# A change to a kernel

A Trainium2 kernel in Tile. Each change is traced through the code before it is run; then its result is given, and at the end why.

## The inputs

From the reference program:

~~~python
kernel_name = 'mk_gps_d1_gnn_r8_e2eb9b'
~~~

The reference program's inputs, by name, type and shape:

~~~text
x: float32 [6250, 256]
src: int32 [106250]
dst: int32 [106250]
edge_attr_64: float32 [106250, 64]
L0_gnn_u: float32 [64, 128]
L0_gnn_W1: float32 [448, 512]
L0_gnn_b1: float32 [512]
L0_gnn_W2: float32 [512, 256]
L0_gnn_b2: float32 [256]
L0_mix_Wq: float32 [4, 256, 256]
L0_mix_Wk: float32 [4, 256, 256]
L0_mix_Wv: float32 [4, 256, 256]
L0_mix_Wo: float32 [4, 256, 256]
L0_mix_bo: float32 [4, 256]
L0_mix_ln1_g: float32 [4, 256]
L0_mix_ln1_b: float32 [4, 256]
L0_mix_W1: float32 [4, 256, 1024]
L0_mix_b1: float32 [4, 1024]
L0_mix_W2: float32 [4, 1024, 256]
L0_mix_b2: float32 [4, 256]
L0_mix_ln2_g: float32 [4, 256]
L0_mix_ln2_b: float32 [4, 256]
L0_ffn_router_w: float32 [32, 256]
L0_ffn_router_b: float32 [32]
L0_ffn_W1: float32 [32, 256, 64]
L0_ffn_b1: float32 [32, 64]
L0_ffn_W2: float32 [32, 64, 256]
L0_ffn_b2: float32 [32, 256]
~~~

## The kernel

This version passes the check below. Parts that the changes do not touch are left out, as marked.

~~~python
from contextlib import ExitStack
import numpy as np
import concourse.bass as bass
import concourse.tile as tile
from concourse import mybir
from concourse._compat import with_exitstack
from concourse.masks import make_identity
F32 = mybir.dt.float32
I32 = mybir.dt.int32
U32 = mybir.dt.uint32
AF = mybir.ActivationFunctionType
ALU = mybir.AluOpType
AX = mybir.AxisListType
PSUM = bass.MemoryType.PSUM
DRAM = bass.MemoryType.DRAM
P = 128
N = 6250
D = 256
E = 106250
DE = 64
NT = (N + P - 1) // P
NG = (N + 511) // 512
HEADS, DH = 8, 32
DEPTH = 4
FF = 1024
NHB = FF // P
GH = 512
NX = 32
XH = 64
EPS = 1e-5
QK_SCALE = DH ** -0.25
ET = (E + P - 1) // P
EB = 4
NEB = (ET + EB - 1) // EB
CB = 1
NTAB = 4
TROWS = 6400
TDUMP = NT * P
SLOTS = N // P + NX
XCAP = 50 * P
XCLEAR = 8 * P
NBIG = N // (XCLEAR + 1)
XROW = D + 3
XW = 2 * XH + D + 1
C_G1, C_B1, C_G2, C_B2 = 0, 8, 16, 24
C_F1 = 32
C_GB = 64
C_U = 68
NCOL = 69
@with_exitstack
def graph_layer_kernel(ctx, tc, x, src, srct, edge, cols, rows, rwt, gw1, gw2, wq, wk, wv, wo, w1, w2, xw, out):
    nc = tc.nc
    ctx.enter_context(tc.manual_schedule())
    dram = ctx.enter_context(tc.tile_pool(name="dram", bufs=1, space=DRAM))
    const = ctx.enter_context(tc.tile_pool(name="const", bufs=1))
    psum = ctx.enter_context(tc.tile_pool(name="psum", bufs=6, space=PSUM))
    def bank(dtype=F32):
        return psum.tile([P, 512], dtype, name="mm")
    def bank2():
        return psum.tile([P, 2, 512], F32, name="seg", bufs=2)
    ident = const.tile([P, P], F32, name="ident")
    make_identity(nc, ident)
    eps = const.tile([P, 1], F32, name="eps")
    nc.vector.memset(eps, EPS)
    col = const.tile([P, NCOL], F32, name="col")
    nc.sync.dma_start(out=col, in_=cols)
    lanes = const.tile([P, P], F32, name="lanes")
    nc.gpsimd.iota(lanes, pattern=[[1, P]], base=0, channel_multiplier=0, allow_small_or_imprecise_dtypes=True)
    first = const.tile([P, NX], F32, name="first")
    nc.gpsimd.iota(first, pattern=[[XCAP, NX]], base=0, channel_multiplier=0, allow_small_or_imprecise_dtypes=True)
    free = const.tile([P, NX], F32, name="free")
    spare = const.tile([1, 1], F32, name="spare")
    tabs = [dram.tile([TROWS, DE + 1], F32, name=f"tab{i}") for i in range(NTAB)]
    xtab = dram.tile([NX * XCAP, XROW], F32, name="xtab")
    def group(g):
        i0 = 4 * g
        n = min(4, NT - i0)
        r = min(P, N - i0 * P)
        return i0, n, r, i0 * P, min(512, N - i0 * P)
    def pairs(n):
        return [(j, min(2, n - j)) for j in range(0, n, 2)]
    def row_bcast(pool, i0, n, name):
        t = pool.tile([P, n], F32, name=name)
        nc.sync.dma_start(out=t, in_=rows[:, i0:i0 + n].to_broadcast([P, n]))
        return t
    def node_rows(t, i0, n, r):
        return t[i0 * P:i0 * P + (n - 1) * P + r, :].rearrange("(j p) d -> p j d", p=r)
    def layernorm(small, n, r, source, dest, keep=None):
        st = small.tile([P, 4, 6], F32, name="st")
        mv = small.tile([P, 4, 2], F32, name="mv")
        sd = small.tile([P, 4], F32, name="sd")
        rs = small.tile([P, 4], F32, name="rs")
        for j in range(n):
            nc.vector.bn_stats(out=st[:r, j, :], in_=source(j))
            nc.vector.bn_aggr(out=mv[:r, j, :], in_=st[:r, j, :])
        nc.scalar.activation(sd[:r, :n], mv[:r, :n, 1], AF.Sqrt, bias=eps[:r], scale=1.0)
        nc.vector.reciprocal(rs[:r, :n], sd[:r, :n])
        if keep is not None:
            nc.vector.tensor_copy(keep[:r, :n, 0], mv[:r, :n, 0])
            nc.vector.tensor_copy(keep[:r, :n, 1], rs[:r, :n])
        for j in range(n):
            nc.vector.tensor_scalar(out=dest(j), in0=source(j), scalar1=mv[:r, j, 0:1], scalar2=rs[:r, j:j + 1],
                                    op0=ALU.subtract, op1=ALU.mult)
    def transposed(hT, z, n, r, cnt, gcol=None, bcol=None):
        for k in range(2):
            ps = bank()
            for j in range(n):
                nc.tensor.transpose(ps[:, j * P:j * P + r], z[j][:r, k * P:(k + 1) * P], ident[:r, :r])
            if gcol is None:
                nc.scalar.copy(hT[:, k, :cnt], ps[:, :cnt])
            else:
                nc.scalar.activation(hT[:, k, :cnt], ps[:, :cnt], AF.Identity,
                                     bias=col[:, bcol + k:bcol + k + 1], scale=col[:, gcol + k:gcol + k + 1])
    with ExitStack() as body:
        small = body.enter_context(tc.tile_pool(name="small", bufs=3))
        state = body.enter_context(tc.tile_pool(name="state", bufs=1))
        wff = body.enter_context(tc.tile_pool(name="wff", bufs=1))
        ffp = body.enter_context(tc.tile_pool(name="ffp", bufs=1))
        X = state.tile([P, NT, D], F32, name="X")
        qT = state.tile([P, 2, N], F32, name="qT")
        M = state.tile([P, 2, D], F32, name="M")
        FFW, BO, B2 = {}, {}, {}
        def load_w1(l):
            FFW["w1", l] = wff.tile([P, 2, FF], F32, name="w1")
            nc.sync.dma_start(out=FFW["w1", l], in_=w1[l].rearrange("(k p) f -> p k f", p=P))
        def load_w2(l):
            FFW["w2", l] = wff.tile([P, NHB, D], F32, name="w2")
            nc.sync.dma_start(out=FFW["w2", l], in_=w2[l].rearrange("(k p) c -> p k c", p=P))
            B2[l] = row_bcast(wff, (DEPTH + l) * D, D, "b2")
        def load_wo(l):
            FFW["wo", l] = wff.tile([P, 2, D], F32, name="wo")
            nc.sync.dma_start(out=FFW["wo", l], in_=wo[l].rearrange("(k p) c -> p k c", p=P))
        def load_bo(l):
            BO[l] = row_bcast(wff, l * D, D, "bo")
        Z2, HT2 = {}, {}
        def attn_out(l, g):
            i0, n, r, t0, cnt = group(g)
            for j0, m in pairs(n):
                ps = bank().rearrange("p (j d) -> p j d", j=2)
                for j in range(m):
                    c0 = t0 + (j0 + j) * P
                    for k in range(2):
                        nc.tensor.matmul(ps[:r, j, :], qT[:, k, c0:c0 + r], M[:, k, :], start=(k == 0), stop=(k == 1))
                xs = X[:r, i0 + j0:i0 + j0 + m, :]
                nc.vector.tensor_tensor(out=xs, in0=ps[:r, :m, :], in1=xs, op=ALU.add)
                nc.vector.tensor_tensor(out=xs, in0=xs, in1=BO[l][:r].unsqueeze(1).to_broadcast([r, m, D]), op=ALU.add)
            z = [ffp.tile([P, D], F32, name="z2", bufs=4) for _ in range(n)]
            layernorm(small, n, r, lambda j: X[:r, i0 + j, :], lambda j: z[j][:r])
            Z2[g] = z
        def attn_out_t(l, g):
            i0, n, r, t0, cnt = group(g)
            HT2[g] = ffp.tile([P, 2, 512], F32, name="hT2")
            transposed(HT2[g], Z2.pop(g), n, r, cnt, C_G2 + 2 * l, C_B2 + 2 * l)
        HID = {}
        def ff_in(l, g):
            i0, n, r, t0, cnt = group(g)
            h, w = HT2.pop(g), FFW["w1", l]
            HID[g] = []
            for b in range(NHB):
                ps = bank()
                for k in range(2):
                    nc.tensor.matmul(ps[:, :cnt], w[:, k, b * P:(b + 1) * P], h[:, k, :cnt], start=(k == 0), stop=(k == 1))
                hid = ffp.tile([P, 512], F32, name="hid", bufs=NHB)
                c = C_F1 + l * NHB + b
                nc.scalar.activation(hid[:, :cnt], ps[:, :cnt], AF.Gelu, bias=col[:, c:c + 1], scale=1.0)
                HID[g].append(hid)
        def ff_out(l, g):
            i0, n, r, t0, cnt = group(g)
            hid, w = HID.pop(g), FFW["w2", l]
            for j0, m in pairs(n):
                ps = bank().rearrange("p (j d) -> p j d", j=2)
                for j in range(m):
                    c0 = (j0 + j) * P
                    for b in range(NHB):
                        nc.tensor.matmul(ps[:r, j, :], hid[b][:, c0:c0 + r], w[:, b, :], start=(b == 0), stop=(b == NHB - 1))
                xs = X[:r, i0 + j0:i0 + j0 + m, :]
                nc.vector.tensor_tensor(out=xs, in0=ps[:r, :m, :], in1=xs, op=ALU.add)
                nc.vector.tensor_tensor(out=xs, in0=xs, in1=B2[l][:r].unsqueeze(1).to_broadcast([r, m, D]), op=ALU.add)
        with ExitStack() as mix:
            wqp = mix.enter_context(tc.tile_pool(name="wqp", bufs=1))
            ap = mix.enter_context(tc.tile_pool(name="ap", bufs=1))
            ep = mix.enter_context(tc.tile_pool(name="ep", bufs=2))
            for g in range(NG):
                i0, n, r, t0, cnt = group(g)
                nc.sync.dma_start(out=X[:r, i0:i0 + n, :], in_=node_rows(x, i0, n, r))
                if g == 0:
                    WQ = {}
                    def load_wqkv(l):
                        t = wqp.tile([P, 2, 3 * D], F32, name="wqkv")
                        for i, w in enumerate((wq, wk, wv)):
                            nc.sync.dma_start(out=t[:, :, i * D:(i + 1) * D], in_=w[l].rearrange("(k p) c -> p k c", p=P))
                        WQ[l] = t
                    load_wqkv(0)
            srcd = ep.tile([P, ET], F32, name="srcd", bufs=1)
            srcf = ep.tile([P, ET], F32, name="srcf", bufs=1)
            nc.sync.dma_start(out=srcd.bitcast(I32), in_=src)
            nc.vector.tensor_copy(srcf, srcd.bitcast(I32))
            dumpi = ep.tile([P, 1], I32, name="dumpi", bufs=1)
            dump = ep.tile([P, 1], F32, name="dump", bufs=1)
# ... lines 200 to 202 left out
            expo = ep.tile([P, 1], F32, name="expo", bufs=1)
            wgt = ep.tile([P, 1], F32, name="wgt", bufs=1)
            twice = ep.tile([P, 1], F32, name="twice", bufs=1)
# ... lines 206 to 208 left out
            ebuf = [ep.tile([P, CB * EB, DE + 2], F32, name=f"edge{i}", bufs=1) for i in range(4)]
# ... lines 210 to 212 left out
            zero = ep.tile([P, 5 * (DE + 1)], F32, name="zero", bufs=1)
# ... lines 214 to 218 left out
            EDGE, ALL, EQ, SUM = {}, {}, {}, {}
            steps = {"load": 0, "match": 0, "sum": 0, "add": 0}
            def edge_load():
# ... lines 222 to 228 left out
                al = ep.tile([P, CB * EB, P], I32, name="all", bufs=2)
# ... lines 230 to 235 left out
            def edge_match():
                b = steps["match"]
                if b >= NEB:
                    return
                steps["match"] += 1
                t0 = b * EB
                m = min(EB, ET - t0)
                eq = ep.tile([P, EB, P], F32, name="eq")
                nc.vector.tensor_tensor(out=eq[:, :m], in0=ALL.pop(b)[:, :m],
                                        in1=srcf[:, t0:t0 + m].unsqueeze(2).to_broadcast([P, m, P]), op=ALU.is_equal)
                EQ[b] = (eq, m)
            def edge_sum():
# ... lines 248 to 253 left out
                ps = psum.tile([P, EB, DE + 2], F32, name="seg", bufs=2)
                for i in range(m):
                    nc.tensor.matmul(ps[:, i, :], eq[:, i, :], e[:, i, :], start=True, stop=True)
                s = ep.tile([P, EB, DE + 2], F32, name="s", bufs=4)
                nc.scalar.copy(s[:, :m], ps[:, :m])
                SUM[b] = (s, m)
            def edge_add():
# ... lines 261 to 266 left out
                a = ep.tile([P, EB], F32, name="a")
                nc.vector.scalar_tensor_tensor(out=a[:, :m], in0=s[:, :m, DE + 1], scalar=twice, in1=srcd[:, t0:t0 + m],
                                               op0=ALU.is_ge, op1=ALU.mult)
                row = ep.tile([P, EB], I32, name="row", bufs=4)
# ... lines 271 to 275 left out
            def edges():
                edge_add()
                edge_sum()
                if steps["match"] + 2 * CB > steps["load"]:
                    edge_load()
                edge_match()
# ... lines 282 to 285 left out
            def norm1(g):
                i0, n, r, t0, cnt = group(g)
                z = ap.tile([P, 4, D], F32, name="z1", bufs=2)
                layernorm(small, n, r, lambda j: X[:r, i0 + j, :], lambda j: z[:r, j, :])
                Z1[g] = z
            def norm1_t(l, g):
                i0, n, r, t0, cnt = group(g)
                HT1[g] = ap.tile([P, 2, 512], F32, name="hT1")
                transposed(HT1[g], [Z1[g][:, j, :] for j in range(n)], n, r, cnt, C_G1 + 2 * l, C_B1 + 2 * l)
            def qk(l, g):
# ... lines 296 to 298 left out
                gm = small.tile([P, 2], F32, name="gm")
# ... lines 300 to 307 left out
                if g:
                    mx = small.tile([P, 2], F32, name="mx")
                    nc.vector.tensor_tensor(out=mx, in0=gm, in1=ctxt["m"], op=ALU.max)
                    alpha = small.tile([P, 2], F32, name="alpha")
# ... lines 312 to 316 left out
                nb = small.tile([P, 2], F32, name="nb")
                nc.vector.tensor_scalar(out=nb, in0=mx, scalar1=-QK_SCALE, scalar2=None, op0=ALU.mult)
                ks = small.tile([P, 2], F32, name="ks")
                ek = []
                for b in range(2):
                    t = ap.tile([P, 512], F32, name="ek", bufs=2)
# ... lines 323 to 328 left out
                else:
                    ctxt["l"] = small.tile([P, 2], F32, name="l", bufs=2)
                    nc.vector.tensor_copy(ctxt["l"], ks)
                qs = []
                for j0, m in pairs(n):
# ... lines 334 to 339 left out
                    q = ap.tile([P, 2 * HEADS, DH], F32, name="q", bufs=2)
                    qp = ps[:r, :m * D].rearrange("p (h d) -> p h d", d=DH)
                    qm = small.tile([P, 2 * HEADS], F32, name="qm")
# ... lines 343 to 347 left out
                for q, mh in qs:
                    sm = small.tile([P, 2 * HEADS], F32, name="sm")
# ... lines 350 to 354 left out
            def context_t(g):
# ... lines 356 to 358 left out
                for b in range(2):
# ... lines 360 to 362 left out
                    t = ap.tile([P, 512], F32, name="kt", bufs=2)
# ... lines 364 to 372 left out
            def context(g):
# ... lines 374 to 380 left out
                if g == 0:
                    ctxt["C"] = ap.tile([P, 2, D], F32, name="C")
# ... lines 383 to 387 left out
            heads = ap.tile([P, P], F32, name="heads")
# ... lines 389 to 391 left out
            def context_out(l):
                rl = small.tile([P, 2], F32, name="rl")
                nc.vector.reciprocal(rl, ctxt["l"])
                C = ctxt["C"]
# ... lines 396 to 400 left out
                GT = ap.tile([P, 512], F32, name="kt", bufs=2).rearrange("p (k c) -> p k c", k=2)
# ... lines 402 to 409 left out
                CT = ap.tile([P, 2, P], F32, name="CT")
# ... lines 411 to 415 left out
            def start(g):
                i0, n, r, t0, cnt = group(g)
                layernorm(small, n, r, lambda j: X[:r, i0 + j, :], lambda j: X[:r, i0 + j, :])
                norm1(g)
# ... lines 420 to 435 left out
            def clear(e):
                nc.sync.dma_start(out=xtab[e * XCAP:e * XCAP + XCLEAR, :].rearrange("(p r) c -> p r c", p=P),
                                  in_=zero[:, :XROW].unsqueeze(1).to_broadcast([P, XCLEAR // P, XROW]))
            for l in range(DEPTH - 1):
# ... lines 440 to 445 left out
                for g in range(NG):
# ... lines 447 to 462 left out
                    norm1_t(l + 1, g)
                    if g + 2 < NG:
                        attn_out(l, g + 2)
                    elif g + 2 == NG:
                        load_bo(l + 1)
                    edges()
                    qk(l + 1, g)
                    edges()
                load_w2(l + 1)
                context_t(NG - 1)
                context(NG - 1)
            while steps["add"] < NEB:
                edges()
            l = DEPTH - 1
            context_out(l)
        with ExitStack() as gs:
            gw = gs.enter_context(tc.tile_pool(name="gw", bufs=1))
            gp = gs.enter_context(tc.tile_pool(name="gp", bufs=1))
            gwx = gw.tile([P, 2, GH], F32, name="gwx")
            gwe = gw.tile([DE, GH], F32, name="gwe")
            gwu = gw.tile([P, GH], F32, name="gwu")
            gwo = gw.tile([P, GH // P, D], F32, name="gwo")
# ... lines 485 to 487 left out
            nc.sync.dma_start(out=gwo, in_=gw2.rearrange("(k p) c -> p k c", p=P))
            gb2 = row_bcast(gw, 2 * DEPTH * D, D, "gb2")
            rb = row_bcast(gw, (2 * DEPTH + 1) * D, NX, "rb")
            rw = gw.tile([P, 2, NX], F32, name="rw")
            nc.sync.dma_start(out=rw, in_=rwt.rearrange("(k p) e -> p k e", p=P))
            gb1 = gw.tile([P, GH // P], F32, name="gb1")
            ps = bank()
            for b in range(GH // P):
                nc.tensor.matmul(ps[:, b:b + 1], gwu[:, b * P:(b + 1) * P], col[:, C_U:C_U + 1], start=True, stop=True)
            nc.vector.tensor_tensor(out=gb1, in0=ps[:, :GH // P], in1=col[:, C_GB:C_GB + GH // P], op=ALU.add)
            before = gw.tile([P, P], F32, name="before")
            nc.gpsimd.memset(before, 1.0)
            nc.gpsimd.affine_select(out=before, in_=before, compare_op=ALU.is_gt, fill=0.0, base=0,
                                    pattern=[[1, P]], channel_multiplier=-1)
            ones = gw.tile([P, P], F32, name="ones")
            nc.vector.memset(ones, 1.0)
            nc.vector.tensor_copy(free, first)
            down = gw.tile([P, NX], F32, name="down")
            nc.vector.tensor_scalar(out=down, in0=lanes[:, :NX], scalar1=-1.0, scalar2=float(NX), op0=ALU.mult, op1=ALU.add)
            number = gw.tile([P, NT], I32, name="number")
            nc.gpsimd.iota(number, pattern=[[P, NT]], base=0, channel_multiplier=1)
            XT, ZX, AGG, GHID, ROWS = {}, {}, {}, {}, {}
            def graph_load(g):
                i0, n, r, t0, cnt = group(g)
                xt = gp.tile([P, 4, D], F32, name="xt", bufs=2)
                nc.sync.dma_start(out=xt[:r, :n, :], in_=node_rows(x, i0, n, r))
                tb = gp.tile([P, NTAB, 4, DE + 1], F32, name="tb")
                for i in range(NTAB):
                    nc.sync.dma_start(out=tb[:r, i, :n, :], in_=node_rows(tabs[i], i0, n, r))
                XT[g] = (xt, tb)
            def graph_in(g):
                i0, n, r, t0, cnt = group(g)
                xt, tb = XT[g]
                zx = [gp.tile([P, D], F32, name="zx", bufs=4) for _ in range(n)]
                layernorm(small, n, r, lambda j: xt[:r, j, :], lambda j: zx[j][:r])
                nc.vector.tensor_tensor(out=tb[:r, 0:2, :n], in0=tb[:r, 0:2, :n], in1=tb[:r, 2:4, :n], op=ALU.add)
                nc.vector.tensor_tensor(out=tb[:r, 0, :n], in0=tb[:r, 0, :n], in1=tb[:r, 1, :n], op=ALU.add)
                rc = small.tile([P, 4], F32, name="rc")
                nc.vector.tensor_scalar(out=rc[:r, :n], in0=tb[:r, 0, :n, DE], scalar1=1.0, scalar2=None, op0=ALU.max)
                nc.vector.reciprocal(rc[:r, :n], rc[:r, :n])
                ag = gp.tile([P, 4, DE], F32, name="ag")
                nc.vector.tensor_tensor(out=ag[:r, :n], in0=tb[:r, 0, :n, :DE],
                                        in1=rc[:r, :n].unsqueeze(2).to_broadcast([r, n, DE]), op=ALU.mult)
                ZX[g], AGG[g] = zx, ag
            def graph_hidden(g):
                i0, n, r, t0, cnt = group(g)
                xT = gp.tile([P, 2, 512], F32, name="xT")
                transposed(xT, ZX.pop(g), n, r, cnt)
                ag = AGG.pop(g)
                ps = bank()
                for j in range(n):
                    nc.tensor.transpose(ps[:DE, j * P:j * P + r], ag[:r, j, :], ident[:r, :r])
                aT = gp.tile([DE, 512], F32, name="aT")
                nc.vector.tensor_copy(aT[:, :cnt], ps[:DE, :cnt])
                GHID[g] = []
                for b in range(GH // P):
                    ps = bank()
                    for k in range(2):
                        nc.tensor.matmul(ps[:, :cnt], gwx[:, k, b * P:(b + 1) * P], xT[:, k, :cnt], start=(k == 0), stop=False)
                    nc.tensor.matmul(ps[:, :cnt], gwe[:, b * P:(b + 1) * P], aT[:, :cnt], start=False, stop=True)
                    h = gp.tile([P, 512], F32, name="gh", bufs=GH // P)
                    nc.scalar.activation(h[:, :cnt], ps[:, :cnt], AF.Relu, bias=gb1[:, b:b + 1], scale=1.0)
                    GHID[g].append(h)
            def graph_out(g):
                i0, n, r, t0, cnt = group(g)
                xt, _ = XT.pop(g)
                h = GHID.pop(g)
                rows = gp.tile([P, 4, XROW], F32, name="rows", bufs=1)
                for j0, m in pairs(n):
                    ps = bank().rearrange("p (j d) -> p j d", j=2)
                    for j in range(m):
                        c0 = (j0 + j) * P
                        for b in range(GH // P):
                            nc.tensor.matmul(ps[:r, j, :], h[b][:, c0:c0 + r], gwo[:, b, :], start=(b == 0), stop=(b == GH // P - 1))
                    xs = X[:r, i0 + j0:i0 + j0 + m, :]
                    nc.vector.tensor_tensor(out=xs, in0=ps[:r, :m, :], in1=xs, op=ALU.add)
                    nc.vector.tensor_tensor(out=xs, in0=xs, in1=gb2[:r].unsqueeze(1).to_broadcast([r, m, D]), op=ALU.add)
                    nc.vector.tensor_tensor(out=rows[:r, j0:j0 + m, :D], in0=xs, in1=xt[:r, j0:j0 + m, :], op=ALU.add)
                nc.vector.tensor_copy(rows[:r, :n, D].bitcast(I32), number[:r, i0:i0 + n])
                z = gp.tile([P, 4, D], F32, name="z3")
                layernorm(small, n, r, lambda j: rows[:r, j, :D], lambda j: z[:r, j, :], keep=rows[:, :, D + 1:])
                ROWS[g] = rows, z
            def route(g):
                i0, n, r, t0, cnt = group(g)
                rows, z = ROWS.pop(g)
                zT = gp.tile([P, 2, 512], F32, name="zT")
                transposed(zT, [z[:, j, :] for j in range(n)], n, r, cnt)
                ps = bank()[:, :n * NX].rearrange("p (j e) -> p j e", e=NX)
                for j in range(n):
                    for k in range(2):
                        nc.tensor.matmul(ps[:r, j, :], zT[:, k, j * P:j * P + r], rw[:, k, :], start=(k == 0), stop=(k == 1))
                def per_node(a):
                    return a[:r, :n].unsqueeze(2).to_broadcast([r, n, NX])
                def per_expert(a):
                    return a[:r].unsqueeze(1).to_broadcast([r, n, NX])
                lg = gp.tile([P, 4, NX], F32, name="lg")
                best = small.tile([P, 4], F32, name="best")
                nc.vector.tensor_tensor(out=lg[:r, :n], in0=ps[:r], in1=per_expert(rb), op=ALU.add)
                nc.vector.tensor_reduce(out=best[:r, :n], in_=lg[:r, :n], axis=AX.X, op=ALU.max)
                nc.vector.tensor_tensor(out=lg[:r, :n], in0=lg[:r, :n], in1=per_node(best), op=ALU.is_equal)
                nc.vector.tensor_tensor(out=lg[:r, :n], in0=lg[:r, :n], in1=per_expert(down), op=ALU.mult)
                nc.vector.tensor_reduce(out=best[:r, :n], in_=lg[:r, :n], axis=AX.X, op=ALU.max)
                oh = gp.tile([P, 4, NX], F32, name="oh")
                nc.vector.tensor_tensor(out=oh[:r, :n], in0=per_expert(down), in1=per_node(best), op=ALU.is_equal)
                ps = bank()[:, :n * NX].rearrange("p (j e) -> p j e", e=NX)
                tot = bank()[:, :NX]
                nc.tensor.matmul(ps[:r], before[:r, :r], oh[:r, :n], start=True, stop=True)
                for j in range(n - 1):
                    nc.tensor.matmul(ps[:r, j + 1:], ones[:r, :r], oh[:r, j:j + 1].to_broadcast([r, n - 1 - j, NX]),
                                     start=False, stop=True, skip_group_check=True)
                for j in range(n):
                    nc.tensor.matmul(tot, ones[:r, :], oh[:r, j], start=(j == 0), stop=(j == n - 1))
                nc.vector.tensor_tensor(out=lg[:r, :n], in0=ps[:r], in1=per_expert(free), op=ALU.add)
                nc.vector.tensor_tensor(out=free, in0=tot, in1=free, op=ALU.add)
                nc.vector.tensor_tensor(out=lg[:r, :n], in0=lg[:r, :n], in1=oh[:r, :n], op=ALU.mult)
                nc.vector.tensor_reduce(out=best[:r, :n], in_=lg[:r, :n], axis=AX.X, op=ALU.add)
                to = small.tile([P, 4], I32, name="to")
                nc.vector.tensor_copy(to[:r, :n], best[:r, :n])
                for j in range(n):
                    st = nc.gpsimd.indirect_dma_start(
                        out=xtab, out_offset=bass.IndirectOffsetOnAxis(ap=to[:r, j:j + 1], axis=0),
                        in_=rows[:r, j, :], in_offset=None)
                    tc.declare_no_dep(st.ins, group="xtab", reason="rows of other nodes")
                    tc.add_to_no_dep_group("xtab", st.ins)
                    nc.gpsimd.memset(spare, 0.0)
            attn_out(l, 0)
            attn_out_t(l, 0)
            graph_load(0)
            attn_out(l, 1)
            for g in range(NG):
                ff_in(l, g)
                graph_in(g)
                if g + 1 < NG:
                    attn_out_t(l, g + 1)
                if g:
                    graph_out(g - 1)
                if g + 1 < NG:
                    graph_load(g + 1)
                ff_out(l, g)
                if g + 2 < NG:
                    attn_out(l, g + 2)
                graph_hidden(g)
                if g:
                    route(g - 1)
            graph_out(NG - 1)
            route(NG - 1)
    mp = ctx.enter_context(tc.tile_pool(name="mp", bufs=1))
    ld = ctx.enter_context(tc.tile_pool(name="ld", bufs=8))
    hbuf = [mp.tile([P, P], F32, name=f"xh{i}") for i in range(3)]
# ... lines 637 to 639 left out
    mine = mp.tile([P, 1], F32, name="mine")
    nc.gpsimd.iota(mine, pattern=[[0, 1]], base=0, channel_multiplier=1, allow_small_or_imprecise_dtypes=True)
    tok = mp.tile([P, SLOTS], I32, name="tok")
    nc.gpsimd.iota(tok, pattern=[[0, SLOTS]], base=N, channel_multiplier=0)
    G, ZT, HX = {}, {}, {}
    def expert_weights(s):
        w = ld.tile([P, XW], F32, name="w")
        if s < NX:
            nc.sync.dma_start(out=w, in_=xw[s])
        else:
            e = nc.sync.value_load(of[s - NX:s - NX + 1, 0:1], min_val=0, max_val=NX - 1)
            nc.sync.dma_start(out=w, in_=xw[bass.ds(e, 1), :, :].rearrange("o p c -> (o p) c"))
        G[s] = w
    def expert_load(s):
        xg = ld.tile([P, XROW], F32, name="xg")
        if s < NX:
            nc.sync.dma_start(out=xg, in_=xtab[s * XCAP:s * XCAP + P, :])
        else:
            a = nc.sync.value_load(of[s - NX:s - NX + 1, 1:2], min_val=0, max_val=NX * XCAP - P)
            nc.sync.dma_start(out=xg, in_=xtab[bass.ds(a, P), :])
        G[s] = (xg, G[s])
    ahead = 6
    for s in range(ahead):
        expert_weights(s)
        expert_load(s)
    count = mp.tile([P, NX], F32, name="count")
    nc.vector.tensor_tensor(out=count, in0=free, in1=first, op=ALU.subtract)
    more_i = mp.tile([P, NX], I32, name="more_i")
    nc.vector.tensor_scalar(out=more_i, in0=count, scalar1=float(P - 1), scalar2=None, op0=ALU.add)
    nc.vector.tensor_scalar(out=more_i, in0=more_i, scalar1=7, scalar2=None, op0=ALU.arith_shift_right)
    more = mp.tile([P, NX], F32, name="more")
    nc.vector.tensor_scalar(out=more, in0=more_i, scalar1=-1.0, scalar2=0.0, op0=ALU.add, op1=ALU.max)
    ends = mp.tile([P, NX], F32, name="ends")
    one_row = mp.tile([P, NX], F32, name="one_row")
    nc.vector.memset(one_row, 1.0)
    nc.vector.tensor_tensor_scan(out=ends, data0=one_row, data1=more, initial=0.0, op0=ALU.mult, op1=ALU.add)
    which = mp.tile([P, 1], F32, name="which")
    sel = mp.tile([P, NX], F32, name="sel")
    nc.vector.tensor_scalar(out=sel, in0=ends, scalar1=mine, scalar2=None, op0=ALU.is_le)
    nc.vector.tensor_reduce(out=which, in_=sel, axis=AX.X, op=ALU.add)
    nc.vector.tensor_scalar(out=which, in0=which, scalar1=float(NX - 1), scalar2=None, op0=ALU.min)
    nc.vector.tensor_scalar(out=sel, in0=lanes[:, :NX], scalar1=which, scalar2=None, op0=ALU.is_equal)
    skip = mp.tile([P, NX], F32, name="skip")
    nc.vector.tensor_tensor(out=skip, in0=ends, in1=more, op=ALU.subtract)
    at = mp.tile([P, 4], F32, name="at")
    nc.vector.tensor_tensor(out=skip, in0=skip, in1=sel, op=ALU.mult)
    nc.vector.tensor_reduce(out=at[:, 0:1], in_=skip, axis=AX.X, op=ALU.add)
    nc.vector.tensor_tensor(out=at[:, 0:1], in0=mine, in1=at[:, 0:1], op=ALU.subtract)
    nc.vector.tensor_scalar(out=at[:, 0:1], in0=at[:, 0:1], scalar1=1.0, scalar2=float(P), op0=ALU.add, op1=ALU.mult)
    nc.vector.tensor_tensor(out=sel, in0=sel, in1=count, op=ALU.mult)
    nc.vector.tensor_reduce(out=at[:, 2:3], in_=sel, axis=AX.X, op=ALU.add)
    nc.vector.tensor_tensor(out=at[:, 2:3], in0=at[:, 2:3], in1=at[:, 0:1], op=ALU.subtract)
    nc.vector.scalar_tensor_tensor(out=at[:, 1:2], in0=at[:, 2:3], scalar=0.0, in1=at[:, 0:1], op0=ALU.is_gt, op1=ALU.mult)
    of = mp.tile([P, 2], I32, name="of")
    nc.vector.tensor_copy(of[:, 0:1], which)
    nc.vector.scalar_tensor_tensor(out=of[:, 1:2], in0=which, scalar=float(XCAP), in1=at[:, 1:2], op0=ALU.mult, op1=ALU.add)
    big = mp.tile([P, NX], F32, name="big")
    nth = mp.tile([P, NX], F32, name="nth")
    nc.vector.tensor_scalar(out=big, in0=count, scalar1=float(XCLEAR), scalar2=None, op0=ALU.is_gt)
    nc.vector.tensor_tensor_scan(out=nth, data0=one_row, data1=big, initial=0.0, op0=ALU.mult, op1=ALU.add)
    each = mp.tile([P, NBIG, NX], F32, name="each")
    part = mp.tile([P, NBIG, NX], F32, name="part")
    full = [P, NBIG, NX]
    nc.vector.tensor_tensor(out=each, in0=nth.unsqueeze(1).to_broadcast(full),
                            in1=lanes[:, 1:NBIG + 1].unsqueeze(2).to_broadcast(full), op=ALU.is_equal)
    nc.vector.tensor_tensor(out=each, in0=each, in1=big.unsqueeze(1).to_broadcast(full), op=ALU.mult)
    own = mp.tile([P, NBIG], F32, name="own")
    row = mp.tile([P, NBIG], F32, name="row")
    nc.vector.tensor_tensor(out=part, in0=each, in1=count.unsqueeze(1).to_broadcast(full), op=ALU.mult)
    nc.vector.tensor_reduce(out=own, in_=part, axis=AX.X, op=ALU.add)
    nc.vector.tensor_tensor(out=part, in0=each, in1=free.unsqueeze(1).to_broadcast(full), op=ALU.mult)
    nc.vector.tensor_reduce(out=row, in_=part, axis=AX.X, op=ALU.add)
    rest = mp.tile([P, NBIG], I32, name="rest")
    nc.vector.tensor_scalar(out=rest, in0=own, scalar1=-1.0, scalar2=None, op0=ALU.mult)
    nc.vector.tensor_scalar(out=rest, in0=rest, scalar1=P - 1, scalar2=None, op0=ALU.bitwise_and)
    nc.vector.tensor_scalar(out=own, in0=rest, scalar1=mine, scalar2=float(1 << 21), op0=ALU.is_le, op1=ALU.mult)
    nc.vector.tensor_tensor(out=row, in0=row, in1=own, op=ALU.add)
    blank = mp.tile([P, XROW], F32, name="blank")
    nc.vector.memset(blank, 0.0)
    rows_i = mp.tile([P, NBIG], I32, name="rows_i")
    nc.vector.tensor_scalar(out=rows_i, in0=row, scalar1=mine, scalar2=None, op0=ALU.add)
    for k in range(NBIG):
        nc.gpsimd.indirect_dma_start(out=xtab, out_offset=bass.IndirectOffsetOnAxis(ap=rows_i[:, k:k + 1], axis=0),
                                     in_=blank, in_offset=None, bounds_check=NX * XCAP - 1, oob_is_err=False)
    ps = bank()
    nc.tensor.transpose(ps[:, :SLOTS - NX], at[:SLOTS - NX, 2:3].to_broadcast([SLOTS - NX, P]), ident[:SLOTS - NX, :SLOTS - NX])
    used = mp.tile([P, SLOTS], I32, name="used")
    nc.vector.tensor_scalar(out=used[:, :NX], in0=count, scalar1=mine, scalar2=None, op0=ALU.is_gt)
    nc.vector.tensor_scalar(out=used[:, NX:], in0=ps[:, :SLOTS - NX], scalar1=mine, scalar2=None, op0=ALU.is_gt)
    def expert_t(s):
        xg, w = G[s]
        z = ld.tile([P, D], F32, name="z", bufs=4)
        nc.vector.tensor_scalar(out=z, in0=xg[:, :D], scalar1=xg[:, D + 1:D + 2], scalar2=xg[:, D + 2:D + 3],
                                op0=ALU.subtract, op1=ALU.mult)
        zv = z.rearrange("p (c k) -> p c k", k=2)
        ps = bank()
        for k in range(2):
            nc.tensor.transpose(ps[:, k * P:(k + 1) * P], zv[:, :, k], ident)
        ZT[s] = zT = ld.tile([P, 2, P], F32, name="zT", bufs=4)
        nc.scalar.copy(zT, ps[:, :2 * P].rearrange("p (k c) -> p k c", k=2))
        nc.vector.copy_predicated(out=tok[:, s:s + 1], mask=used[:, s:s + 1], data=xg[:, D:D + 1].bitcast(I32))
    def expert_hidden(s):
        xg, w = G[s]
        zT = ZT.pop(s)
        ps = bank()
        for k in range(2):
            nc.tensor.matmul(ps[:XH, :P], w[:, k * XH:(k + 1) * XH], zT[:, k, :], start=(k == 0), stop=(k == 1))
        h = hbuf[s % 3]
        nc.scalar.activation(h[:XH, :], ps[:XH, :P], AF.Relu, bias=w[:XH, XW - 1:], scale=1.0)
        HX[s] = h
    def expert_out(s):
        xg, w = G.pop(s)
        h = HX.pop(s)
        ps = bank()
        nc.tensor.matmul(ps[:, :D], h, w[:, 2 * XH:2 * XH + D], start=True, stop=True)
        o = ld.tile([P, D], F32, name="o", bufs=4)
        nc.vector.scalar_tensor_tensor(out=o, in0=ps[:, :D], scalar=0.0, in1=xg[:, :D], op0=ALU.max, op1=ALU.add)
        st = nc.gpsimd.indirect_dma_start(out=out, out_offset=bass.IndirectOffsetOnAxis(ap=tok[:, s:s + 1], axis=0),
                                          in_=o, in_offset=None, bounds_check=N - 1, oob_is_err=False)
        tc.declare_no_dep(st.ins, group="out", reason="rows of other nodes")
        tc.add_to_no_dep_group("out", st.ins)
        nc.gpsimd.memset(spare, 0.0)
    for s in range(SLOTS + 2):
        if s + ahead < SLOTS:
            expert_weights(s + ahead)
            expert_load(s + ahead)
        if s >= 2:
            expert_out(s - 2)
        if 1 <= s < SLOTS + 1:
            expert_hidden(s - 1)
        if s < SLOTS:
            expert_t(s)
def _laid_out(i):
    src = np.concatenate([i["src"], np.full(P * ET - E, N, i["src"].dtype)]).reshape(P, ET)
    edge = i["edge_attr_64"]
    edge = np.concatenate([edge, np.zeros((P * ET - E, DE), edge.dtype)]).reshape(P, ET, DE)
    def cols(a):
        return np.asarray(a).reshape(-1, P).T
    col = np.concatenate([cols(i[f"L0_mix_{n}"]) for n in ("ln1_g", "ln1_b", "ln2_g", "ln2_b", "b1")]
                         + [cols(i["L0_gnn_b1"]), cols(i["L0_gnn_u"][0])], axis=1)
    row = np.concatenate([np.asarray(i[n]).reshape(-1)
                          for n in ("L0_mix_bo", "L0_mix_b2", "L0_gnn_b2", "L0_ffn_router_b")])[None]
    b1 = np.asarray(i["L0_ffn_b1"])
    xw2 = np.concatenate([i["L0_ffn_W2"], i["L0_ffn_b2"][:, None, :]], axis=1)
    xw2 = np.concatenate([xw2, np.concatenate([b1, np.zeros((NX, 1), b1.dtype)], axis=1)[:, :, None]], axis=2)
    xw2 = np.concatenate([xw2, np.zeros((NX, P - XH - 1, D + 1), b1.dtype)], axis=1)
    xw = np.concatenate([np.asarray(i["L0_ffn_W1"]).reshape(NX, P, 2 * XH), xw2], axis=2)
    return {
        "x": i["x"], "src": src, "srct": src.T.reshape(1, -1), "edge": edge, "cols": col, "rows": row, "rwt": np.asarray(i["L0_ffn_router_w"]).T,
        "gw1": i["L0_gnn_W1"], "gw2": i["L0_gnn_W2"], "wq": i["L0_mix_Wq"], "wk": i["L0_mix_Wk"], "wv": i["L0_mix_Wv"],
        "wo": i["L0_mix_Wo"], "w1": i["L0_mix_W1"], "w2": i["L0_mix_W2"], "xw": xw,
    }
def kernel(**inputs):
    import concourse.bacc as bacc
    from concourse.bass_utils import run_bass_kernel_spmd
    nc = bacc.Bacc("TRN2", target_bir_lowering=False, num_devices=1)
    arrays, args = {}, []
    for name, a in _laid_out(inputs).items():
        a = np.ascontiguousarray(a)
        arrays[f"in_{name}"] = a
        args.append(nc.dram_tensor(f"in_{name}", a.shape, mybir.dt.from_np(a.dtype), kind="ExternalInput").ap())
    args.append(nc.dram_tensor("out_x", (N, D), F32, kind="ExternalOutput").ap())
    with tile.TileContext(nc) as tc:
        graph_layer_kernel(tc, *args)
    r = run_bass_kernel_spmd(nc, [arrays], core_ids=[0])
    return r.results[0]["out_x"]
~~~

## The check

Each version is built for the chip and then run in the instruction-level simulator with its race detector on. The run must end, and the outputs must be finite and agree with the reference within bounds. A version can fail by a data race, a semaphore race, a deadlock, NaN or inf, wrong values, a read of memory that it has not written, or a refusal by the build. The simulator fills memory that was never written with NaN and refuses most reads of bytes that still belong to an earlier tile. Tile gives a tile its slot at its first write; tiles of one tag take their slots in the order in which the code first writes them, while other ready work may be reordered; a deadlock over slots is found when the kernel is built.

## Change 1, to the kernel above

~~~diff
--- before.py
+++ after.py
@@ -7,6 +7,7 @@
 from concourse.masks import make_identity
 F32 = mybir.dt.float32
 I32 = mybir.dt.int32
+BF16 = mybir.dt.bfloat16
 U32 = mybir.dt.uint32
 AF = mybir.ActivationFunctionType
 ALU = mybir.AluOpType
@@ -495,18 +496,18 @@
             for b in range(GH // P):
                 nc.tensor.matmul(ps[:, b:b + 1], gwu[:, b * P:(b + 1) * P], col[:, C_U:C_U + 1], start=True, stop=True)
             nc.vector.tensor_tensor(out=gb1, in0=ps[:, :GH // P], in1=col[:, C_GB:C_GB + GH // P], op=ALU.add)
-            before = gw.tile([P, P], F32, name="before")
+            before = gw.tile([P, P], BF16, name="before")
             nc.gpsimd.memset(before, 1.0)
             nc.gpsimd.affine_select(out=before, in_=before, compare_op=ALU.is_gt, fill=0.0, base=0,
                                     pattern=[[1, P]], channel_multiplier=-1)
-            ones = gw.tile([P, P], F32, name="ones")
+            ones = gw.tile([P, P], BF16, name="ones")
             nc.vector.memset(ones, 1.0)
             nc.vector.tensor_copy(free, first)
             down = gw.tile([P, NX], F32, name="down")
             nc.vector.tensor_scalar(out=down, in0=lanes[:, :NX], scalar1=-1.0, scalar2=float(NX), op0=ALU.mult, op1=ALU.add)
             number = gw.tile([P, NT], I32, name="number")
             nc.gpsimd.iota(number, pattern=[[P, NT]], base=0, channel_multiplier=1)
-            XT, ZX, AGG, GHID, ROWS = {}, {}, {}, {}, {}
+            XT, ZX, AGG, GT, GHID, ROWS, OH = {}, {}, {}, {}, {}, {}, {}
             def graph_load(g):
                 i0, n, r, t0, cnt = group(g)
                 xt = gp.tile([P, 4, D], F32, name="xt", bufs=2)
@@ -529,7 +530,7 @@
                 nc.vector.tensor_tensor(out=ag[:r, :n], in0=tb[:r, 0, :n, :DE],
                                         in1=rc[:r, :n].unsqueeze(2).to_broadcast([r, n, DE]), op=ALU.mult)
                 ZX[g], AGG[g] = zx, ag
-            def graph_hidden(g):
+            def graph_hidden_t(g):
                 i0, n, r, t0, cnt = group(g)
                 xT = gp.tile([P, 2, 512], F32, name="xT")
                 transposed(xT, ZX.pop(g), n, r, cnt)
@@ -539,6 +540,10 @@
                     nc.tensor.transpose(ps[:DE, j * P:j * P + r], ag[:r, j, :], ident[:r, :r])
                 aT = gp.tile([DE, 512], F32, name="aT")
                 nc.vector.tensor_copy(aT[:, :cnt], ps[:DE, :cnt])
+                GT[g] = xT, aT
+            def graph_hidden(g):
+                i0, n, r, t0, cnt = group(g)
+                xT, aT = GT.pop(g)
                 GHID[g] = []
                 for b in range(GH // P):
                     ps = bank()
@@ -567,9 +572,11 @@
                 z = gp.tile([P, 4, D], F32, name="z3")
                 layernorm(small, n, r, lambda j: rows[:r, j, :D], lambda j: z[:r, j, :], keep=rows[:, :, D + 1:])
                 ROWS[g] = rows, z
-            def route(g):
-                i0, n, r, t0, cnt = group(g)
-                rows, z = ROWS.pop(g)
+            def per_expert(r, n, a):
+                return a[:r].unsqueeze(1).to_broadcast([r, n, NX])
+            def choose(g):
+                i0, n, r, t0, cnt = group(g)
+                rows, z = ROWS[g]
                 zT = gp.tile([P, 2, 512], F32, name="zT")
                 transposed(zT, [z[:, j, :] for j in range(n)], n, r, cnt)
                 ps = bank()[:, :n * NX].rearrange("p (j e) -> p j e", e=NX)
@@ -578,17 +585,20 @@
                         nc.tensor.matmul(ps[:r, j, :], zT[:, k, j * P:j * P + r], rw[:, k, :], start=(k == 0), stop=(k == 1))
                 def per_node(a):
                     return a[:r, :n].unsqueeze(2).to_broadcast([r, n, NX])
-                def per_expert(a):
-                    return a[:r].unsqueeze(1).to_broadcast([r, n, NX])
                 lg = gp.tile([P, 4, NX], F32, name="lg")
                 best = small.tile([P, 4], F32, name="best")
-                nc.vector.tensor_tensor(out=lg[:r, :n], in0=ps[:r], in1=per_expert(rb), op=ALU.add)
+                nc.vector.tensor_tensor(out=lg[:r, :n], in0=ps[:r], in1=per_expert(r, n, rb), op=ALU.add)
                 nc.vector.tensor_reduce(out=best[:r, :n], in_=lg[:r, :n], axis=AX.X, op=ALU.max)
                 nc.vector.tensor_tensor(out=lg[:r, :n], in0=lg[:r, :n], in1=per_node(best), op=ALU.is_equal)
-                nc.vector.tensor_tensor(out=lg[:r, :n], in0=lg[:r, :n], in1=per_expert(down), op=ALU.mult)
+                nc.vector.tensor_tensor(out=lg[:r, :n], in0=lg[:r, :n], in1=per_expert(r, n, down), op=ALU.mult)
                 nc.vector.tensor_reduce(out=best[:r, :n], in_=lg[:r, :n], axis=AX.X, op=ALU.max)
-                oh = gp.tile([P, 4, NX], F32, name="oh")
-                nc.vector.tensor_tensor(out=oh[:r, :n], in0=per_expert(down), in1=per_node(best), op=ALU.is_equal)
+                oh = gp.tile([P, 4, NX], BF16, name="oh")
+                nc.vector.tensor_tensor(out=oh[:r, :n], in0=per_expert(r, n, down), in1=per_node(best), op=ALU.is_equal)
+                OH[g] = oh, lg, best
+            def route(g):
+                i0, n, r, t0, cnt = group(g)
+                rows, z = ROWS.pop(g)
+                oh, lg, best = OH.pop(g)
                 ps = bank()[:, :n * NX].rearrange("p (j e) -> p j e", e=NX)
                 tot = bank()[:, :NX]
                 nc.tensor.matmul(ps[:r], before[:r, :r], oh[:r, :n], start=True, stop=True)
@@ -597,7 +607,7 @@
                                      start=False, stop=True, skip_group_check=True)
                 for j in range(n):
                     nc.tensor.matmul(tot, ones[:r, :], oh[:r, j], start=(j == 0), stop=(j == n - 1))
-                nc.vector.tensor_tensor(out=lg[:r, :n], in0=ps[:r], in1=per_expert(free), op=ALU.add)
+                nc.vector.tensor_tensor(out=lg[:r, :n], in0=ps[:r], in1=per_expert(r, n, free), op=ALU.add)
                 nc.vector.tensor_tensor(out=free, in0=tot, in1=free, op=ALU.add)
                 nc.vector.tensor_tensor(out=lg[:r, :n], in0=lg[:r, :n], in1=oh[:r, :n], op=ALU.mult)
                 nc.vector.tensor_reduce(out=best[:r, :n], in_=lg[:r, :n], axis=AX.X, op=ALU.add)
@@ -610,10 +620,10 @@
                     tc.declare_no_dep(st.ins, group="xtab", reason="rows of other nodes")
                     tc.add_to_no_dep_group("xtab", st.ins)
                     nc.gpsimd.memset(spare, 0.0)
+            graph_load(0)
             attn_out(l, 0)
+            attn_out(l, 1)
             attn_out_t(l, 0)
-            graph_load(0)
-            attn_out(l, 1)
             for g in range(NG):
                 ff_in(l, g)
                 graph_in(g)
@@ -621,15 +631,20 @@
                     attn_out_t(l, g + 1)
                 if g:
                     graph_out(g - 1)
+                graph_hidden_t(g)
                 if g + 1 < NG:
                     graph_load(g + 1)
                 ff_out(l, g)
+                if g:
+                    choose(g - 1)
                 if g + 2 < NG:
                     attn_out(l, g + 2)
                 graph_hidden(g)
+                if g + 1 == NG:
+                    graph_out(g)
                 if g:
                     route(g - 1)
-            graph_out(NG - 1)
+            choose(NG - 1)
             route(NG - 1)
     mp = ctx.enter_context(tc.tile_pool(name="mp", bufs=1))
     ld = ctx.enter_context(tc.tile_pool(name="ld", bufs=8))
@@ -641,7 +656,7 @@
     nc.gpsimd.iota(mine, pattern=[[0, 1]], base=0, channel_multiplier=1, allow_small_or_imprecise_dtypes=True)
     tok = mp.tile([P, SLOTS], I32, name="tok")
     nc.gpsimd.iota(tok, pattern=[[0, SLOTS]], base=N, channel_multiplier=0)
-    G, ZT, HX = {}, {}, {}
+    G, Z, ZT, HX = {}, {}, {}, {}
     def expert_weights(s):
         w = ld.tile([P, XW], F32, name="w")
         if s < NX:
@@ -693,51 +708,54 @@
     of = mp.tile([P, 2], I32, name="of")
     nc.vector.tensor_copy(of[:, 0:1], which)
     nc.vector.scalar_tensor_tensor(out=of[:, 1:2], in0=which, scalar=float(XCAP), in1=at[:, 1:2], op0=ALU.mult, op1=ALU.add)
-    big = mp.tile([P, NX], F32, name="big")
-    nth = mp.tile([P, NX], F32, name="nth")
-    nc.vector.tensor_scalar(out=big, in0=count, scalar1=float(XCLEAR), scalar2=None, op0=ALU.is_gt)
-    nc.vector.tensor_tensor_scan(out=nth, data0=one_row, data1=big, initial=0.0, op0=ALU.mult, op1=ALU.add)
-    each = mp.tile([P, NBIG, NX], F32, name="each")
-    part = mp.tile([P, NBIG, NX], F32, name="part")
-    full = [P, NBIG, NX]
-    nc.vector.tensor_tensor(out=each, in0=nth.unsqueeze(1).to_broadcast(full),
-                            in1=lanes[:, 1:NBIG + 1].unsqueeze(2).to_broadcast(full), op=ALU.is_equal)
-    nc.vector.tensor_tensor(out=each, in0=each, in1=big.unsqueeze(1).to_broadcast(full), op=ALU.mult)
-    own = mp.tile([P, NBIG], F32, name="own")
-    row = mp.tile([P, NBIG], F32, name="row")
-    nc.vector.tensor_tensor(out=part, in0=each, in1=count.unsqueeze(1).to_broadcast(full), op=ALU.mult)
-    nc.vector.tensor_reduce(out=own, in_=part, axis=AX.X, op=ALU.add)
-    nc.vector.tensor_tensor(out=part, in0=each, in1=free.unsqueeze(1).to_broadcast(full), op=ALU.mult)
-    nc.vector.tensor_reduce(out=row, in_=part, axis=AX.X, op=ALU.add)
-    rest = mp.tile([P, NBIG], I32, name="rest")
-    nc.vector.tensor_scalar(out=rest, in0=own, scalar1=-1.0, scalar2=None, op0=ALU.mult)
-    nc.vector.tensor_scalar(out=rest, in0=rest, scalar1=P - 1, scalar2=None, op0=ALU.bitwise_and)
-    nc.vector.tensor_scalar(out=own, in0=rest, scalar1=mine, scalar2=float(1 << 21), op0=ALU.is_le, op1=ALU.mult)
-    nc.vector.tensor_tensor(out=row, in0=row, in1=own, op=ALU.add)
-    blank = mp.tile([P, XROW], F32, name="blank")
-    nc.vector.memset(blank, 0.0)
-    rows_i = mp.tile([P, NBIG], I32, name="rows_i")
-    nc.vector.tensor_scalar(out=rows_i, in0=row, scalar1=mine, scalar2=None, op0=ALU.add)
-    for k in range(NBIG):
-        nc.gpsimd.indirect_dma_start(out=xtab, out_offset=bass.IndirectOffsetOnAxis(ap=rows_i[:, k:k + 1], axis=0),
-                                     in_=blank, in_offset=None, bounds_check=NX * XCAP - 1, oob_is_err=False)
-    ps = bank()
-    nc.tensor.transpose(ps[:, :SLOTS - NX], at[:SLOTS - NX, 2:3].to_broadcast([SLOTS - NX, P]), ident[:SLOTS - NX, :SLOTS - NX])
     used = mp.tile([P, SLOTS], I32, name="used")
     nc.vector.tensor_scalar(out=used[:, :NX], in0=count, scalar1=mine, scalar2=None, op0=ALU.is_gt)
-    nc.vector.tensor_scalar(out=used[:, NX:], in0=ps[:, :SLOTS - NX], scalar1=mine, scalar2=None, op0=ALU.is_gt)
-    def expert_t(s):
+    def other_rows():
+        big = mp.tile([P, NX], F32, name="big")
+        nth = mp.tile([P, NX], F32, name="nth")
+        nc.vector.tensor_scalar(out=big, in0=count, scalar1=float(XCLEAR), scalar2=None, op0=ALU.is_gt)
+        nc.vector.tensor_tensor_scan(out=nth, data0=one_row, data1=big, initial=0.0, op0=ALU.mult, op1=ALU.add)
+        each = mp.tile([P, NBIG, NX], F32, name="each")
+        part = mp.tile([P, NBIG, NX], F32, name="part")
+        full = [P, NBIG, NX]
+        nc.vector.tensor_tensor(out=each, in0=nth.unsqueeze(1).to_broadcast(full),
+                                in1=lanes[:, 1:NBIG + 1].unsqueeze(2).to_broadcast(full), op=ALU.is_equal)
+        nc.vector.tensor_tensor(out=each, in0=each, in1=big.unsqueeze(1).to_broadcast(full), op=ALU.mult)
+        own = mp.tile([P, NBIG], F32, name="own")
+        row = mp.tile([P, NBIG], F32, name="row")
+        nc.vector.tensor_tensor(out=part, in0=each, in1=count.unsqueeze(1).to_broadcast(full), op=ALU.mult)
+        nc.vector.tensor_reduce(out=own, in_=part, axis=AX.X, op=ALU.add)
+        nc.vector.tensor_tensor(out=part, in0=each, in1=free.unsqueeze(1).to_broadcast(full), op=ALU.mult)
+        nc.vector.tensor_reduce(out=row, in_=part, axis=AX.X, op=ALU.add)
+        rest = mp.tile([P, NBIG], I32, name="rest")
+        nc.vector.tensor_scalar(out=rest, in0=own, scalar1=-1.0, scalar2=None, op0=ALU.mult)
+        nc.vector.tensor_scalar(out=rest, in0=rest, scalar1=P - 1, scalar2=None, op0=ALU.bitwise_and)
+        nc.vector.tensor_scalar(out=own, in0=rest, scalar1=mine, scalar2=float(1 << 21), op0=ALU.is_le, op1=ALU.mult)
+        nc.vector.tensor_tensor(out=row, in0=row, in1=own, op=ALU.add)
+        blank = mp.tile([P, XROW], F32, name="blank")
+        nc.vector.memset(blank, 0.0)
+        rows_i = mp.tile([P, NBIG], I32, name="rows_i")
+        nc.vector.tensor_scalar(out=rows_i, in0=row, scalar1=mine, scalar2=None, op0=ALU.add)
+        for k in range(NBIG):
+            nc.gpsimd.indirect_dma_start(out=xtab, out_offset=bass.IndirectOffsetOnAxis(ap=rows_i[:, k:k + 1], axis=0),
+                                         in_=blank, in_offset=None, bounds_check=NX * XCAP - 1, oob_is_err=False)
+        ps = bank()
+        nc.tensor.transpose(ps[:, :SLOTS - NX], at[:SLOTS - NX, 2:3].to_broadcast([SLOTS - NX, P]), ident[:SLOTS - NX, :SLOTS - NX])
+        nc.vector.tensor_scalar(out=used[:, NX:], in0=ps[:, :SLOTS - NX], scalar1=mine, scalar2=None, op0=ALU.is_gt)
+    def expert_z(s):
         xg, w = G[s]
-        z = ld.tile([P, D], F32, name="z", bufs=4)
+        Z[s] = z = ld.tile([P, D], F32, name="z", bufs=4)
         nc.vector.tensor_scalar(out=z, in0=xg[:, :D], scalar1=xg[:, D + 1:D + 2], scalar2=xg[:, D + 2:D + 3],
                                 op0=ALU.subtract, op1=ALU.mult)
+        nc.vector.copy_predicated(out=tok[:, s:s + 1], mask=used[:, s:s + 1], data=xg[:, D:D + 1].bitcast(I32))
+    def expert_t(s):
+        z = Z.pop(s)
         zv = z.rearrange("p (c k) -> p c k", k=2)
         ps = bank()
         for k in range(2):
             nc.tensor.transpose(ps[:, k * P:(k + 1) * P], zv[:, :, k], ident)
         ZT[s] = zT = ld.tile([P, 2, P], F32, name="zT", bufs=4)
         nc.scalar.copy(zT, ps[:, :2 * P].rearrange("p (k c) -> p k c", k=2))
-        nc.vector.copy_predicated(out=tok[:, s:s + 1], mask=used[:, s:s + 1], data=xg[:, D:D + 1].bitcast(I32))
     def expert_hidden(s):
         xg, w = G[s]
         zT = ZT.pop(s)
@@ -759,16 +777,21 @@
         tc.declare_no_dep(st.ins, group="out", reason="rows of other nodes")
         tc.add_to_no_dep_group("out", st.ins)
         nc.gpsimd.memset(spare, 0.0)
+    expert_z(0)
     for s in range(SLOTS + 2):
+        if s + 1 < SLOTS:
+            expert_z(s + 1)
+        if s < SLOTS:
+            expert_t(s)
+        if 1 <= s < SLOTS + 1:
+            expert_hidden(s - 1)
+        if s >= 2:
+            expert_out(s - 2)
         if s + ahead < SLOTS:
             expert_weights(s + ahead)
             expert_load(s + ahead)
-        if s >= 2:
-            expert_out(s - 2)
-        if 1 <= s < SLOTS + 1:
-            expert_hidden(s - 1)
-        if s < SLOTS:
-            expert_t(s)
+        if s == 2:
+            other_rows()
 def _laid_out(i):
     src = np.concatenate([i["src"], np.full(P * ET - E, N, i["src"].dtype)]).reshape(P, ET)
     edge = i["edge_attr_64"]
~~~

### Trace

1. The diff in order.
 - `BF16` is added. `before`, `ones` and later `oh` become bf16.
 - `GT` and `OH` dictionaries are added.
 - `graph_hidden` splits into `graph_hidden_t` (tags `xT`, `aT`, banks `mm`) and `graph_hidden` (tag `gh`).
 - `per_expert` moves out and takes `r, n`. `route` splits into `choose` (tags `zT`, `lg`, `best`, `oh`) and `route` (tag `to`, banks, scatter into `xtab`).
 - The preamble becomes `graph_load(0)`, `attn_out(l, 0)`, `attn_out(l, 1)`, `attn_out_t(l, 0)`.
 - In the loop, `graph_hidden_t(g)` precedes `graph_load(g + 1)`, `choose(g - 1)` follows `ff_out`, and on the last trip `graph_out(g)` stands before `route(g - 1)`.
 - Expert phase: `Z` is added, the blank-row code moves into `other_rows()` run at `s == 2`, `expert_t` splits into `expert_z` and `expert_t`, and the loop order is reversed.

2. Is bf16 exact for the counts? `before`, `ones` and `oh` hold only 0 and 1. Both operands of each matmul are bf16 and the PSUM tile is F32. The Trainium skill's page "TensorE: Matmul & The Clock Gate" states that accumulation is FP32 into PSUM, so the sums are exact integers. `free` (up to 32*6400 = 204800) stays F32 and never passes through bf16. `lg * oh` mixes F32 and bf16 SBUF inputs on VectorE, which computes in fp32 internally. No narrow PSUM write arises, as `oh` is in SBUF. The `start=False` matmuls follow the `start=True` one over the whole `ps[:r]`, unchanged.

3. Names: `per_expert(r, n, rb)`, `(r, n, down)` and `(r, n, free)` all receive local `r, n`. `OH[g] = oh, lg, best` is filled in `choose(g)` and popped in `route(g)`. `choose` reads `ROWS[g]` without popping; `route` pops it. `GT` in `context_out` is a separate local name. All defined before use.

4. The preamble. `z2` has `bufs=4`. Group 0 has n=4, so `attn_out(l, 0)` fills all four slots, and `attn_out(l, 1)` needs four more before `attn_out_t(l, 0)` is written in code. Does that close a circle? VectorE stops at the first `z2` write of group 1. Before it VectorE has done both evacuations `out=xs, in0=ps[...]` of group 1, all `bn_stats` and `reciprocal`. TensorE therefore finishes group 1's matmuls and reaches the transposes of group 0, which need only `z2` of group 0 (written earlier) and two `mm` banks out of six, with the group-1 banks already evacuated. ScalarE's `Sqrt` is fed by work before the stop. The transposes free `z2` without any later VectorE instruction, so this inversion crosses engines and resolves, even with each engine in code order.

5. Middle trip, g=5. `graph_out(4)` writes `rows(4)` (bufs=1); `rows(3)` was read by `route(3)` at the end of trip 4. `z3(4)` follows `choose(3)` of trip 4. `xT(5)`, `aT(5)` follow `graph_hidden(4)`. `graph_load(6)` takes an `xt` slot freed by `graph_out(4)`, and `tb` freed by `graph_in(5)`. `gh(5)` follows `graph_out(4)`. `lg`, `oh` and `zT` of 4 follow `route(3)` and `choose(3)`. Every slot there is freed by earlier code.

6. Last trip, g=12 (NG=13, group 12 has i0=48, n=1, r=106). The order is `graph_out(11)`, `graph_hidden_t(12)`, `ff_out(12)`, `choose(11)`, `graph_hidden(12)`, `graph_out(12)`, `route(11)`. `graph_out(12)` takes a new tile by `rows = gp.tile([P, 4, XROW], F32, name="rows", bufs=1)`. The sole slot still holds `rows(11)`, whose last readers are the scatters `in_=rows[:r, j, :]` of `route(11)`, written later. Is this harmless like step 4?

7. Following the chain: the first write of `rows(12)` is `nc.vector.tensor_tensor(out=rows[:r, j0:j0 + m, :D], in0=xs, ...)`. It waits for four scatters of `route(11)`. Each scatter reads `to`, which comes from `nc.vector.tensor_copy(to[:r, :n], best[:r, :n])`, and that from five earlier VectorE lines of `route(11)`, starting at `out=lg[:r, :n], in0=ps[:r], in1=per_expert(r, n, free)`. All those VectorE lines stand after the blocked write in code, on the same engine. "PSUM — Partial Sum Buffer" in the Trainium skill gives VectorE's queue as strict FIFO. In code order, VectorE waits for DMAs that wait for VectorE.

8. Could the scheduler lift `route(11)` over the blocked write? Its data dependencies allow it: `oh`, `lg` and `best` come from `choose(11)`, `mm` banks are available, and no tag of `route` is first written by the blocked part. However, the kernel enters `tc.manual_schedule()`, which by its name holds to the written order. With that order the circle is certain; with free reordering it would dissolve. Nothing printed shows such reordering under this mode.

9. Expert loop, first trips. `ahead = 6` fills slots 0 to 5. `expert_z(0)`, then s=0: `expert_z(1)`, `expert_t(0)`, load 6. At s=2: `expert_out(0)` pops `G[0]`, then `expert_weights(8)` takes the slot of 0 among 8. `z` with bufs=4 holds two live tiles; `hbuf[s % 3]` keeps its distance. Last trips: `expert_z(s + 1)` is guarded by `s + 1 < SLOTS`, and `expert_out` runs to s=SLOTS+1.

10. `other_rows()` at s=2. `used[:, :NX]` is written before the loop; `used[:, NX:]` at s=2, and first read by `expert_z(32)` at s=31. Slots from 32 load at s=26, after the blank scatters, so the zeroed rows are ready. Loads already issued touch only the first 128 rows of an expert, while blanks lie past `XCLEAR` = 1024. `of` is still built before the loop. These accesses stand closed, with the dependency on `xtab` tracked since the blank scatter declares no exemption.

11. Weighing: precision, names, the expert phase and the `z2` inversion hold. The one open circle is `rows` with one slot on the last trip, same-engine in VectorE. The forecast is a deadlock over that slot, found when the kernel is built; the remaining doubt is whether the scheduler may move `route(11)` ahead.

Verdict before the run: it deadlocks (chance of passing: 21 in 100).

### Result

The version deadlocked.

~~~text
DeadlockException: Deadlock detected!
Tile rows_21181 (needed by I-21189, InstTensorTensor from kernel.py::570) is waiting for a slot of tag 'rows' (without tag= or offset=, a tile's tag is its name) of pool 'gp' (bufs=1); all of that tag's slots are held by rows_21057.
If the tiles on a line above must be live at the same time, raise bufs= for their tag or give some of them another tag.
  line 825, in kernel: with tile.TileContext(nc) as tc:
~~~

## Trying a fix

Steps 6 and 7 found it: `rows_21181`, needed by I-21189, fits `rows(12)`, `rows_21057` fits `rows(11)`, bufs=1 of pool `gp`. The last trip must write `route(11)` before `graph_out(12)`; a second 4144-byte `rows` buffer would strain an SBUF that already looks nearly full.

~~~diff
--- before.py
+++ after.py
@@ -641,8 +641,8 @@
                     attn_out(l, g + 2)
                 graph_hidden(g)
+                if g:
+                    route(g - 1)
                 if g + 1 == NG:
                     graph_out(g)
-                if g:
-                    route(g - 1)
             choose(NG - 1)
             route(NG - 1)
~~~

The scatters of `route(11)` now precede the first write of `rows(12)`, so the slot is freed by earlier code. `z3(12)` still follows `choose(11)`, and `choose(12)` follows `route(11)`, which frees `lg` and `oh`. No space is added, and the split stages and bf16 counts stay. The deadlock hid the expert phase, whose new order and late `other_rows()` have not yet been run; their tags and reads appear closed, so passing is likely. Chance of passing: 87 in 100.

The patched version passed the check.

The run confirms that writing `route(11)` before `graph_out(12)` cures the fault for the check; the patched version was not run on a chip. It gives up only the last trip's early `graph_out(g)`, so its matmuls no longer precede `route(11)`. The cause's "must write" is too strong: a second `rows` slot would also break the circle, and that SBUF lacks room for it was not tested.

## Why change 1 failed

The deciding rule is that a tile takes its slot at its first write, and a single slot is free only after the old tile's last reader. The first half is the check's statement; the second agrees with the message, in which `rows_21057` still holds the only slot. With each engine kept to the written order, a wait for that slot cannot resolve when the last reader needs later instructions of the waiting engine. Before the change, `graph_out(NG - 1)` stood after the loop, behind `route(NG - 2)`, and that order protected the slot.

On a chip. The build stops while the instructions are being ordered, so no program exists and nothing reaches a chip.

The trace in hindsight. The forecast of a deadlock was right, and steps 6 and 7 decided it.

Step 7 miscounts: it says `to` comes "from five earlier VectorE lines of `route(11)`". Four stand before the `tensor_copy`, and three of them lead to `best`, since the `free` update does not feed it. The circle is unaffected.

Step 8 read `tc.manual_schedule()` "by its name"; the deadlock agrees with that reading for this case. The patched version keeps the rest of change 1, so the preamble's `z2` order in step 4, the bf16 counts in step 2 and the expert phase in steps 9 and 10 met no failure under the check.

To carry over. When a change moves a producer call ahead of the previous group's consumer in a manually scheduled kernel, check each tag it first writes whose slots, one or more, may all still be held. If every one of those slots has a reader left that is, or depends through data, slots or queue order on, a later instruction of the engine doing that write, the build deadlocks. Run the special last trip by hand as well as a middle one.
